# A change to a kernel

A Trainium2 kernel in Tile for eight cores. Each change is traced through the code before it is run; then its result is given, and at the end why.

## The inputs

From the reference program:

~~~python
kernel_name = 'mk_prb_d1_jaxref_r2_d10c29'
_drawn_inputs = setup_float32
def setup_float32(seed: int=0):
    np.random.seed(seed)
    _w = jnp.asarray
    def _L0_attn_setup():
        import jax, jax.numpy as jnp
        import numpy as np
        B, S, D, H = (4, 1024, 512, 16)
        HD = D // H
        key = jax.random.key(0)
        ks = jax.random.split(key, 5)
        s = 1.0 / np.sqrt(D)
        return {'x': jax.random.normal(ks[0], (B, S, D), dtype=jnp.float32), 'W_attn': jax.random.normal(ks[1], (D, 3 * D), dtype=jnp.float32) * s, 'b_attn': jnp.zeros((3 * D,), dtype=jnp.float32), 'W_proj': jax.random.normal(ks[2], (D, D), dtype=jnp.float32) * s, 'b_proj': jnp.zeros((D,), dtype=jnp.float32)}
    _L0_attn_in = _L0_attn_setup()
    def _L0_ffn_setup():
        import jax, jax.numpy as jnp
        import numpy as np
        BLOCK = 16
        _GRID = jnp.array([0.0, 0.5, 1.0, 1.5, 2.0, 3.0, 4.0, 6.0], dtype=jnp.float32)
        _MID = jnp.array([0.25, 0.75, 1.25, 1.75, 2.5, 3.5, 5.0], dtype=jnp.float32)
        def fp4_quant_dequant(x):
            shape = x.shape
            xb = x.reshape(shape[:-1] + (shape[-1] // BLOCK, BLOCK))
            scale = jnp.max(jnp.abs(xb), axis=-1, keepdims=True) / 6.0
            scale = jnp.maximum(scale, jnp.float32(1e-12))
            xn = xb / scale
            idx = jnp.searchsorted(_MID, jnp.abs(xn))
            q = _GRID[idx] * jnp.sign(xn) * scale
            return q.reshape(shape)
        def fp4_linear(x, w):
            xq = fp4_quant_dequant(x)
            wq = fp4_quant_dequant(w)
            return jnp.einsum('bsk,nk->bsn', xq, wq)
        key = jax.random.key(0)
        k1, k2, k3, k4 = jax.random.split(key, 4)
        H, I = (512, 1408)
        x = jax.random.normal(k1, (4, 2048, H), dtype=jnp.float32)
        w_gate = jax.random.normal(k2, (I, H), dtype=jnp.float32) * 0.02
        w_up = jax.random.normal(k3, (I, H), dtype=jnp.float32) * 0.02
        w_down = jax.random.normal(k4, (H, I), dtype=jnp.float32) * 0.02
        return {'x': x, 'w_gate': w_gate, 'w_up': w_up, 'w_down': w_down}
    _L0_ffn_in = _L0_ffn_setup()
    _d = {'L0_attn_x': _L0_attn_in['x'], 'L0_attn_W_attn': _L0_attn_in['W_attn'], 'L0_attn_b_attn': _L0_attn_in['b_attn'], 'L0_attn_W_proj': _L0_attn_in['W_proj'], 'L0_attn_b_proj': _L0_attn_in['b_proj'], 'L0_ffn_w_gate': _L0_ffn_in['w_gate'], 'L0_ffn_w_up': _L0_ffn_in['w_up'], 'L0_ffn_w_down': _L0_ffn_in['w_down']}
    _x0 = _d['L0_attn_x']
    _d['L0_attn_x'] = jax.random.normal(jax.random.fold_in(jax.random.key(0), 1), (8, 1024, 512), dtype=_x0.dtype)
    del _x0
    return _d
def setup_float32(seed=0):
    import zlib
    import numpy as np
    out = dict(_drawn_inputs(seed))
    spreads = {'L0_attn_b_attn': (0.0, 0.1), 'L0_attn_b_proj': (0.0, 0.1)}
    factors = {}
    for name, (base, spread) in spreads.items():
        noise = np.random.default_rng([zlib.crc32(name.encode()), seed]).standard_normal(out[name].shape)
        drawn = base * np.exp(spread * noise) if base else spread * noise
        out[name] = jnp.asarray(drawn.astype(out[name].dtype))
    for name, factor in factors.items():
        out[name] = (out[name] * factor).astype(out[name].dtype)
    return out
def setup_inputs():
    return {k: jnp.asarray(v).astype(jnp.bfloat16) for k, v in setup_float32(0).items()}
~~~

## The kernel

This version passes the check below.

~~~python
from contextlib import ExitStack
import concourse.bass as bass
from concourse import mybir
from concourse.libnrt import PhysicalAddress, get_dma_mask_from_physical, logical_to_physical_core_id
from concourse.masks import make_identity
BF = mybir.dt.bfloat16
F = mybir.dt.float32
F16 = mybir.dt.float16
I16 = mybir.dt.int16
I32 = mybir.dt.int32
A = mybir.AluOpType
ACT = mybir.ActivationFunctionType
X = mybir.AxisListType.X
S, D, H, HD, I = 1024, 512, 16, 32, 1408
NT = S // 128
SCALE = HD ** -0.5
SAFE = 110000.0
LIFT = 2.0**14
BITS9 = 1.5 * 2.0**32
RG = [list(range(8))]
def input_shard_spec():
    mesh = ("core_a", "core_b", "hbm")
    return {
        "L0_attn_x": (mesh, None, None),
        "L0_ffn_w_gate": (mesh, None),
        "L0_ffn_w_up": (mesh, None),
        "L0_ffn_w_down": (mesh, None),
    }
def quant_chain(nc, pool, src, dst, G, B, tag, floor=1e-12, off=False):
    N = G * 16 * B
    def v4(t, n=16):
        return t[:, : G * n * B].rearrange("p (g e b) -> p g e b", g=G, b=B)
    t0 = pool.tile([128, N], BF, name=f"q0{tag}")
    t1 = pool.tile([128, N], F16, name=f"q1{tag}")
    t2 = pool.tile([128, N], F16, name=f"q2{tag}")
    mm = pool.tile([128, N // 2], BF, name=f"q3{tag}")
    sc = pool.tile([128, G * B], BF, name=f"q4{tag}")
    rf = pool.tile([128, G * B], BF, name=f"q5{tag}")
    a = v4(t0)
    nc.vector.tensor_scalar(t0[:].bitcast(I16), src.bitcast(I16), 0x7FFF, None, op0=A.bitwise_and)
    yield
    m = v4(mm, 8)
    nc.vector.tensor_tensor(m, a[:, :, 0:8, :], a[:, :, 8:16, :], op=A.max)
    yield
    nc.vector.tensor_tensor(m[:, :, 0:4, :], m[:, :, 0:4, :], m[:, :, 4:8, :], op=A.max)
    nc.vector.tensor_tensor(m[:, :, 0:2, :], m[:, :, 0:2, :], m[:, :, 2:4, :], op=A.max)
    yield
    nc.vector.tensor_tensor(m[:, :, 0:1, :], m[:, :, 0:1, :], m[:, :, 1:2, :], op=A.max)
    s3 = sc[:].rearrange("p (g b) -> p g b", g=G)
    nc.vector.tensor_scalar(s3, m[:, :, 0, :], LIFT / 6.0, LIFT * floor, op0=A.mult, op1=A.max)
    with nc.allow_low_precision(reason="block scale reciprocal, rounded to bf16"):
        nc.vector.reciprocal(rf[:], sc[:])
    yield
    sb = s3[:, :, None, :].to_broadcast([128, G, 16, B])
    rb = rf[:].rearrange("p (g b) -> p g b", g=G)[:, :, None, :].to_broadcast([128, G, 16, B])
    srcv = src.rearrange("p (g e b) -> p g e b", g=G, b=B)
    nc.vector.tensor_tensor(v4(t1), srcv, rb, op=A.mult)
    yield
    nc.vector.tensor_scalar(t2[:].bitcast(I16), t1[:].bitcast(I16), BITS9, BITS9, op0=A.add, op1=A.subtract)
    yield
    eng = nc.gpsimd if off else nc.vector
    eng.tensor_tensor(dst.rearrange("p (g e b) -> p g e b", g=G, b=B), v4(t2), sb, op=A.mult)
    yield
def drain(gen):
    for _ in gen:
        pass
def kernel(tc, ins, outs):
    body(tc, ins, outs, force_slow=False)
def body(tc, ins, outs, force_slow):
    nc = tc.nc
    out = outs[0]
    x = ins["L0_attn_x"]
    es = ExitStack()
    with es:
        sb = es.enter_context(tc.sbuf_pool(name="sb", bufs=1))
        wallg = sb.tile([128, 8, 1408], BF, name="wallg")
        walld = sb.tile([128, 8, 704], BF, name="walld")
        xt = sb.tile([128, NT, 512], BF, name="xt")
        wpt = sb.tile([128, 4, 512], BF, name="wpt")
        xqT = sb.tile([128, 4, S], BF, name="xqT")
        qk = sb.tile([128, 8, S], BF, name="qk")
        vv = sb.tile([128, NT, H, 33], BF, name="vv")
        xc = sb.tile([128, NT, 512], F, name="xc")
        xn = sb.tile([128, NT, 512], BF, name="xn")
        sendg = sb.tile([128, 1408], BF, name="sendg")
        sendd = sb.tile([128, 704], BF, name="sendd")
        cb = sb.tile([128, 512], F, name="cb")
        flag = sb.tile([1, 1], I32, name="flag")
        wd = sb.tile([128, 704], BF, name="wd")
        wdp = sb.tile([128, 704], BF, name="wdp")
        wdq = sb.tile([128, 704], BF, name="wdq")
        ident = sb.tile([128, 128], BF, name="ident")
        dags = [nc.dram_tensor(f"ag{t}", [8, 128, 512], BF) for t in range(NT)]
        cc = es.enter_context(
            tc.collective(replica_groups=RG, shared_outs=[wallg[:], walld[:]] + [d[:] for d in dags], sems=NT + 2)
        )
        def tp(pool, dst, src, t0, t1, eng):
            for t in range(t0, t1, 2):
                pt = pool.tile([128, 4, 256], BF, name="pt")
                for u in range(2):
                    for kc in range(4):
                        nc.tensor.transpose(
                            pt[:, kc, 128 * u : 128 * u + 128], src[:, t + u, 128 * kc : 128 * kc + 128], ident[:]
                        )
                if eng is nc.scalar:
                    nc.scalar.copy(dst[:, :, 128 * t : 128 * t + 256], pt[:])
                else:
                    nc.vector.tensor_copy(dst[:, :, 128 * t : 128 * t + 256], pt[:])
        with (
            tc.manual_schedule(
                engines={
                    mybir.EngineType.PE,
                    mybir.EngineType.Activation,
                    mybir.EngineType.DVE,
                    mybir.EngineType.Pool,
                    mybir.EngineType.SP,
                }
            ),
            tc.sbuf_pool(name="pa", bufs=1) as pa,
            tc.psum_pool(name="ppa", bufs=3) as ppa,
        ):
            gu = pa.tile([128, 3, 512], BF, name="gu")
            wat = pa.tile([128, 4, 1536], BF, name="wat")
            brow = pa.tile([12, 128], BF, name="brow")
            bprow = pa.tile([1, 512], BF, name="bprow")
            nc.vector.memset(gu[64:128, 2, :], 0.0)
            xr = x[:, :, :].rearrange("o (t p) d -> p (o t) d", p=128)
            wg, wu = ins["L0_ffn_w_gate"], ins["L0_ffn_w_up"]
            wdn = ins["L0_ffn_w_down"]
            wsrc = ins["L0_attn_W_attn"][:, :].rearrange("(b kc el) n -> el b kc n", kc=4, el=4)
            nc.sync.dma_start(out=xt[:, 0:2, :], in_=xr[:, 0:2, :])
            nc.scalar.dma_start(out=xt[:, 2:4, :], in_=xr[:, 2:4, :])
            for el in range(4):
                eng = nc.scalar if el == 1 else nc.sync
                eng.dma_start(out=wat[32 * el : 32 * el + 32, :, 0:1024], in_=wsrc[el][:, :, 0:1024])
            nc.sync.dma_start(out=brow[:], in_=ins["L0_attn_b_attn"][:].rearrange("(c p) -> c p", p=128))
            nc.sync.dma_start(out=xt[:, 4:8, :], in_=xr[:, 4:8, :])
            nc.sync.dma_start(out=gu[:, 0, :], in_=wg[0:128, :])
            nc.sync.dma_start(out=gu[48:128, 1, :], in_=wu[0:80, :])
            nc.sync.dma_start(out=gu[0:48, 1, :], in_=wg[128:176, :])
            nc.sync.dma_start(out=gu[0:96, 2, :], in_=wu[80:176, :])
            for el in range(4):
                nc.sync.dma_start(out=wat[32 * el : 32 * el + 32, :, 1024:1536], in_=wsrc[el][:, :, 1024:1536])
            nc.sync.dma_start(out=wd[0:64, :], in_=wdn[:, 0:704])
            nc.sync.dma_start(out=wd[64:128, :], in_=wdn[:, 704:1408])
            nc.sync.dma_start(out=wpt[:], in_=ins["L0_attn_W_proj"][:, :].rearrange("(k p) n -> p k n", p=128))
            nc.sync.dma_start(out=bprow[:], in_=ins["L0_attn_b_proj"][:].rearrange("(o n) -> o n", o=1))
            make_identity(nc, ident[:])
            mhalf = pa.tile([128, NT], F, name="mhalf")
            nc.gpsimd.memset(mhalf[:], -0.5)
            ones = pa.tile([1, 128], BF, name="ones")
            nc.gpsimd.memset(ones[:], 1.0)
            blk = pa.tile([128, 4], BF, name="blk")
            nc.gpsimd.memset(blk[:], 0.0)
            for h in range(4):
                nc.gpsimd.memset(blk[32 * h : 32 * h + 32, h : h + 1], 1.0)
            nc.gpsimd.memset(vv[:, :, :, 32:33], 1.0)
            warm = pa.tile([128, 512], BF, name="warm")
            nc.vector.memset(warm[:], 0.0)
            st = pa.tile([128, NT, 6], F, name="st")
            ag = pa.tile([128, NT, 2], F, name="ag")
            rs = pa.tile([128, NT], F, name="rs")
            nb = pa.tile([128, NT], F, name="nb")
            xnT = pa.tile([128, 4, S], BF, name="xnT")
            def stats(t0, t1):
                for t in range(t0, t1):
                    nc.vector.bn_stats(st[:, t, :], xt[:, t, :])
                    nc.vector.bn_aggr(ag[:, t, :], st[:, t, :])
                nc.vector.tensor_scalar(rs[:, t0:t1], ag[:, t0:t1, 1], 1e-5, None, op0=A.add)
                nc.gpsimd.tensor_tensor(rs[:, t0:t1], rs[:, t0:t1], mhalf[:, t0:t1], op=A.pow)
            def offset(t0, t1):
                nc.vector.scalar_tensor_tensor(
                    nb[:, t0:t1], ag[:, t0:t1, 0], -1.0, rs[:, t0:t1], op0=A.mult, op1=A.mult
                )
            def apply(t, eng):
                o = xn[:, t, :].rearrange("p (e b) -> p b e", e=16)
                i = xt[:, t, :].rearrange("p (b e) -> p b e", e=16)
                if eng is nc.scalar:
                    nc.scalar.activation(o, i, ACT.Identity, scale=rs[:, t : t + 1], bias=nb[:, t : t + 1])
                else:
                    nc.vector.tensor_scalar(o, i, rs[:, t : t + 1], nb[:, t : t + 1], op0=A.mult, op1=A.add)
            bcol = pa.tile([128, 8], F, name="bcol")
            bvb = pa.tile([128, 4, 128], BF, name="bvb")
            wp = pa.tile([128, 1536], BF, name="wp")
            wq = pa.tile([128, 1536], BF, name="wq")
            for _ in range(10):
                ps = ppa.tile([128, 512], F, name="mm")
                nc.tensor.matmul(ps[:], warm[:, 0:128], warm[:], start=True, stop=True)
            nq = ppa.tile([128, 256], F, name="nq", bufs=1)
            sqs = [pa.tile([128, S], BF, name=f"sq{c}") for c in range(8)]
            def qk_chunk(c, hf):
                ps = ppa.tile([128, 512], F, name="mm")
                for kc in range(4):
                    nc.tensor.matmul(
                        ps[:],
                        wat[:, kc, 128 * c : 128 * c + 128],
                        xnT[:, kc, 512 * hf : 512 * hf + 512],
                        start=kc == 0,
                        stop=kc == 3,
                    )
                cs = slice(512 * hf, 512 * hf + 512)
                nc.scalar.activation(qk[:, c, cs], ps[:], ACT.Identity, bias=bcol[:, c : c + 1])
                nc.gpsimd.tensor_tensor(sqs[c][:, cs], qk[:, c, cs], qk[:, c, cs], op=A.mult)
            def norms(c, hf):
                for t in range(4 * hf, 4 * hf + 4):
                    j = 32 * c + 4 * t
                    nc.tensor.matmul(
                        nq[:, j : j + 4],
                        sqs[c][:, 128 * t : 128 * t + 128],
                        blk[:],
                        start=(c == 0 and t == 0),
                        stop=True,
                        skip_group_check=True,
                    )
            def v_tile(t):
                ps = ppa.tile([128, 512], F, name="mm")
                for kc in range(4):
                    nc.tensor.matmul(
                        ps[:],
                        xnT[:, kc, 128 * t : 128 * t + 128],
                        wat[:, kc, 1024:1536],
                        start=kc == 0,
                        stop=kc == 3,
                    )
                nc.scalar.copy(vv[:, t, :, 0:32], ps[:].rearrange("p (h d) -> p h d", d=32))
            def wcopy(k):
                nc.scalar.copy(
                    wp[:, 512 * k : 512 * k + 512].rearrange("p (e b) -> p b e", e=16),
                    gu[:, k, :].rearrange("p (b e) -> p b e", e=16),
                )
            def steps(gen, n):
                for _ in range(n):
                    next(gen, None)
            stats(0, 4)
            offset(0, 4)
            for t in range(4):
                apply(t, nc.vector if t % 2 else nc.scalar)
            tp(ppa, xnT, xn, 0, 2, nc.scalar)
            tp(ppa, xnT, xn, 2, 4, nc.vector)
            bps = ppa.tile([128, 12], BF, name="bps", bufs=1)
            nc.tensor.transpose(bps[:], brow[:], ident[0:12, 0:12])
            nc.vector.tensor_copy(bcol[:], bps[:, 0:8])
            nc.vector.tensor_copy(bvb[:], bps[:, 8:12, None].to_broadcast([128, 4, 128]))
            stats(4, 8)
            for c in range(4):
                qk_chunk(c, 0)
            wcopy(0)
            qk_chunk(4, 0)
            wcopy(1)
            wcopy(2)
            offset(4, 8)
            for t in range(4, 8):
                apply(t, nc.vector)
            qk_chunk(5, 0)
            qw = quant_chain(nc, pa, wp[:, 0:1536], wq[:, 0:1536], 3, 32, "w")
            steps(qw, 2)
            qk_chunk(6, 0)
            tp(ppa, xnT, xn, 4, 6, nc.scalar)
            qk_chunk(7, 0)
            tp(ppa, xnT, xn, 6, 8, nc.vector)
            drain(qw)
            qk_chunk(0, 1)
            norms(0, 0)
            nc.scalar.copy(
                wdp[:].rearrange("p (e b) -> p b e", e=16),
                wd[:].rearrange("p (b e) -> p b e", e=16),
            )
            for c in range(1, 6):
                qk_chunk(c, 1)
                norms(c, 0)
            for kp in range(2):
                pt = ppa.tile([128, 1024], BF, name="pt")
                for kk in range(2):
                    kc = 2 * kp + kk
                    for k in range(3):
                        n = 128 if k < 2 else 96
                        nc.tensor.transpose(
                            pt[:, 352 * kk + 128 * k : 352 * kk + 128 * k + n],
                            wq[0:n, 512 * k + 128 * kc : 512 * k + 128 * kc + 128],
                            ident[0:n, 0:n],
                        )
                nc.vector.tensor_copy(
                    sendg[:, 704 * kp : 704 * kp + 704].rearrange("p (k e b) -> p k e b", k=4, b=11),
                    pt[:, 0:704].rearrange("p (k b e) -> p k e b", k=4, b=11),
                )
            qk_chunk(6, 1)
            norms(6, 0)
            inc = cc.remote_dma_broadcast_einops(
                wallg[:], sendg[:], remote_sem=cc.sems[NT], repeat="R p f -> S p R f"
            )
            cc.wait_inc(cc.sems[NT], inc, acquire=[wallg[:]])
            qk_chunk(7, 1)
            norms(7, 0)
            for t in range(3):
                v_tile(t)
                for c in range(3 * t, min(8, 3 * t + 3)):
                    norms(c, 1)
            xq = pa.tile([128, 2, 512], BF, name="xq")
            qx = quant_chain(
                nc, pa, xn[:, 0:2, :].rearrange("p t d -> p (t d)"), xq[:].rearrange("p t d -> p (t d)"), 2, 32, "x"
            )
            steps(qx, 6)
            v_tile(3)
            v_tile(4)
            m2 = pa.tile([128, 2], BF, name="m2")
            nc.vector.tensor_reduce(m2[:], nq[:].rearrange("p (a n) -> p a n", a=2), axis=X, op=A.max)
            v_tile(5)
            mt = ppa.tile([1, 256], F, name="mm")
            nc.tensor.matmul(mt[:, 0:128], m2[:, 0:1], ident[:], start=True, stop=True)
            nc.tensor.matmul(mt[:, 128:256], m2[:, 1:2], ident[:], start=False, stop=True, skip_group_check=True)
            mx = pa.tile([1, 2], F, name="mx")
            nc.vector.tensor_reduce(mx[:], mt[:].rearrange("p (a n) -> p a n", a=2), axis=X, op=A.max)
            pr = pa.tile([1, 1], F, name="pr")
            nc.vector.tensor_tensor(pr[:], mx[:, 0:1], mx[:, 1:2], op=A.mult)
            nc.vector.tensor_scalar(flag[:], pr[:], -1.0 if force_slow else SAFE, None, op0=A.is_le)
            v_tile(6)
            cbp = ppa.tile([128, 512], F, name="mm")
            for c in range(4):
                nc.tensor.matmul(cbp[:], bvb[:, c, :], wpt[:, c, :], start=c == 0, stop=False)
            nc.tensor.matmul(cbp[:], ones[:], bprow[:], start=False, stop=True)
            nc.vector.tensor_copy(cb[:], cbp[:])
            drain(qx)
            v_tile(7)
            tp(ppa, xqT, xq, 0, 2, nc.vector)
        safe = nc.values_load(flag[0:1, 0:1], min_val=0, max_val=1)
        with tc.If(safe == 0):
            with tc.sbuf_pool(name="psl", bufs=1) as sl, tc.psum_pool(name="pps", bufs=1) as pps:
                ya = sl.tile([128, NT, 512], BF, name="ya")
                msk = sl.tile([128, 15, 128], BF, name="msk")
                nc.vector.memset(msk[:], 0.0)
                nc.gpsimd.affine_select(
                    msk[:], msk[:], pattern=[[-128, 15], [-1, 128]], compare_op=A.is_ge, fill=-1e37,
                    base=896, channel_multiplier=1,
                )
                with tc.For_i(0, NT, 1) as qt:
                    with tc.For_i(0, 4, 1) as c:
                        qs = sl.tile([128, 128], BF, name="qs")
                        nc.vector.tensor_copy(qs[:], qk[:, bass.ds(c, 1), bass.ds(qt * 128, 128)])
                        ks = sl.tile([128, S], BF, name="ks")
                        nc.vector.tensor_copy(ks[:], qk[:, bass.ds(c + 4, 1), :])
                        vs = sl.tile([128, NT, 4, 33], BF, name="vs")
                        nc.vector.tensor_copy(vs[:], vv[:, :, bass.ds(c * 4, 4), :])
                        ms = sl.tile([128, S], BF, name="ms")
                        nc.vector.tensor_copy(
                            ms[:].rearrange("p (a b) -> p a b", a=8), msk[:, bass.ds(7 - qt, 8), :]
                        )
                        y4 = sl.tile([128, 128], BF, name="y4")
                        for u in range(4):
                            sp = pps.tile([128, S], F, name="sp")
                            for k0 in (0, 512):
                                nc.tensor.matmul(
                                    sp[:, k0 : k0 + 512], qs[32 * u : 32 * u + 32, :],
                                    ks[32 * u : 32 * u + 32, k0 : k0 + 512], start=True, stop=True,
                                )
                            ss = sl.tile([128, S], F, name="ss")
                            nc.vector.tensor_tensor(ss[:], sp[:], ms[:], op=A.add)
                            nm = sl.tile([128, 1], F, name="nm")
                            nc.vector.tensor_reduce(nm[:], ss[:], axis=X, op=A.max)
                            nc.vector.tensor_scalar(nm[:], nm[:], -SCALE, None, op0=A.mult)
                            pb = sl.tile([128, S], BF, name="pb")
                            ls = sl.tile([128, 1], F, name="ls")
                            nc.scalar.activation(pb[:], ss[:], ACT.Exp, bias=nm[:], scale=SCALE, accum_out=ls[:])
                            ptp = pps.tile([128, S], BF, name="ptp")
                            for k in range(NT):
                                nc.tensor.transpose(
                                    ptp[:, 128 * k : 128 * k + 128], pb[:, 128 * k : 128 * k + 128], ident[:]
                                )
                            pts = sl.tile([128, S], BF, name="pts")
                            nc.vector.tensor_copy(pts[:], ptp[:])
                            yp = pps.tile([128, 32], F, name="yp")
                            for k in range(NT):
                                nc.tensor.matmul(
                                    yp[:], pts[:, 128 * k : 128 * k + 128], vs[:, k, u, 0:32],
                                    start=k == 0, stop=k == NT - 1,
                                )
                            nc.vector.reciprocal(ls[:], ls[:])
                            nc.vector.tensor_scalar(y4[:, 32 * u : 32 * u + 32], yp[:], ls[:], None, op0=A.mult)
                        nc.vector.tensor_copy(ya[:, bass.ds(qt, 1), bass.ds(c * 128, 128)], y4[:])
                with tc.For_i(0, NT, 1) as qt:
                    yr = sl.tile([128, 512], BF, name="yr")
                    nc.vector.tensor_copy(yr[:], ya[:, bass.ds(qt, 1), :])
                    ytp = pps.tile([128, 512], BF, name="ytp")
                    for kc in range(4):
                        nc.tensor.transpose(
                            ytp[:, 128 * kc : 128 * kc + 128], yr[:, 128 * kc : 128 * kc + 128], ident[:]
                        )
                    yts = sl.tile([128, 512], BF, name="yts")
                    nc.vector.tensor_copy(yts[:], ytp[:])
                    op = pps.tile([128, 512], F, name="op")
                    for kc in range(4):
                        nc.tensor.matmul(
                            op[:], yts[:, 128 * kc : 128 * kc + 128], wpt[:, kc, :], start=kc == 0, stop=kc == 3
                        )
                    nc.vector.tensor_tensor(
                        xt[:, bass.ds(qt, 1), :], xt[:, bass.ds(qt, 1), :], op[:, None, :], op=A.add
                    )
                nc.vector.memset(qk[:, 0:4, :], 0.0)
                nc.vector.memset(vv[:, :, :, 0:32], 0.0)
        pb2 = es.enter_context(tc.sbuf_pool(name="pb2", bufs=2))
        pp = es.enter_context(tc.psum_pool(name="pp", bufs=1))
        pid = nc.sync.partition_id()
        done = [0]
        ys = {}
        hTs = {}
        hbs = {}
        y_ready = set()
        xq_ready = {0, 1}
        def attention(tiles):
            t0, nt = tiles[0], len(tiles)
            q0, W = 128 * t0, 128 * nt
            nk = t0 + nt
            ya = pb2.tile([128, nt, 512], BF, name=f"ya{t0}", bufs=1)
            for j, t in enumerate(tiles):
                ys[t] = ya[:, j, :]
            steps = [(c, k) for c in range(4) for k in range(nk)]
            live = {}
            av = None
            LAG = 2
            for i in range(len(steps) + LAG):
                if i < len(steps):
                    c, k = steps[i]
                    lo = max(0, 128 * k - q0)
                    sp = pp.tile([128, 4, 512], F, name="sp")
                    for u in range(4):
                        nc.tensor.matmul(
                            sp[:, u, lo:W],
                            qk[32 * u : 32 * u + 32, 4 + c, 128 * k : 128 * k + 128],
                            qk[32 * u : 32 * u + 32, c, q0 + lo : q0 + W],
                            start=True,
                            stop=True,
                        )
                    pe = pb2.tile([128, 4, 384], BF, name="pe", bufs=4)
                    for u in (0, 2):
                        nc.scalar.activation(
                            pe[:, u : u + 2, lo:W], sp[:, u : u + 2, lo:W], ACT.Exp, scale=SCALE
                        )
                    if 128 * k >= q0:
                        nc.gpsimd.affine_select(
                            pe[:, :, lo : lo + 128], pe[:, :, lo : lo + 128], pattern=[[0, 4], [1, 128]],
                            compare_op=A.is_ge, fill=0.0, base=0, channel_multiplier=-1,
                        )
                    live[i] = pe
                    done[0] += W - lo + 160
                yield
                if i >= LAG:
                    c, k = steps[i - LAG]
                    pe = live.pop(i - LAG)
                    if k == 0:
                        av = pp.tile([128, 3, 4, 33], F, name="av")
                    for j in range(max(0, k - t0), nt):
                        for u in range(4):
                            nc.tensor.matmul(
                                av[:, j, u, :],
                                pe[:, u, 128 * j : 128 * j + 128],
                                vv[:, k, 4 * c + u, :],
                                start=(k == 0 and j == 0 and u == 0),
                                stop=True,
                                skip_group_check=True,
                            )
                    if k == nk - 1:
                        rl = pb2.tile([128, 3, 4], F, name="rl")
                        nc.vector.reciprocal(rl[:, 0:nt, :], av[:, 0:nt, :, 32])
                        nc.vector.tensor_tensor(
                            ya[:, :, 128 * c : 128 * c + 128].rearrange("p t (u d) -> p t u d", u=4),
                            av[:, 0:nt, :, 0:32],
                            rl[:, 0:nt, :, None].to_broadcast([128, nt, 4, 32]),
                            op=A.mult,
                        )
                        if c == 3:
                            y_ready.update(tiles)
                yield
        def gate_up(t):
            while t not in xq_ready:
                yield "blocked"
            hb = pb2.tile([128, 1408], BF, name="hb")
            hbs[t] = hb
            hv = hb[:].rearrange("p (f e b) -> p f e b", f=2, e=16)
            for g in range(4):
                gp = pp.tile([128, 352], F, name="gp")
                up = pp.tile([128, 352], F, name="up")
                for dst, o in ((gp, 0), (up, 176)):
                    for kc in range(4):
                        nc.tensor.matmul(
                            dst[:].rearrange("p (r n) -> p r n", r=2),
                            xqT[:, kc, 128 * t : 128 * t + 128],
                            wallg[:, 2 * g : 2 * g + 2, 352 * kc + o : 352 * kc + o + 176],
                            start=kc == 0,
                            stop=kc == 3,
                        )
                    if o == 0:
                        th = pb2.tile([128, 352], BF, name="th")
                        nc.scalar.activation(th[:], gp[:], ACT.Tanh, scale=0.5)
                        h1 = pb2.tile([128, 352], BF, name="h1")
                        nc.vector.scalar_tensor_tensor(h1[:], th[:], 1.0, gp[:], op0=A.add, op1=A.mult)
                        yield
                bo = 22 * (g % 2)
                nc.vector.tensor_tensor(
                    hv[:, g // 2, :, bo : bo + 22].rearrange("p e (r b) -> p e r b", r=2),
                    h1[:].rearrange("p (r e b) -> p e r b", r=2, e=16),
                    up[:].rearrange("p (r e b) -> p e r b", r=2, e=16),
                    op=A.mult,
                )
                yield
        def down(t, po, last):
            for c in range(11):
                nc.tensor.matmul(
                    po[:].rearrange("p (r n) -> p r n", r=8),
                    hTs[t][:, c, :],
                    walld[:, :, 64 * c : 64 * c + 64],
                    start=c == 0,
                    stop=last and c == 10,
                )
                if c % 3 == 2:
                    yield
        pending = []
        def send_out(t, po, batch=1):
            ot = pb2.tile([128, 512], BF, name="ot", bufs=4)
            nc.vector.tensor_tensor(ot[:], po[:], xc[:, t, :], op=A.add)
            pending.append((t, ot))
            if len(pending) < batch:
                return
            todo = pending[:]
            pending.clear()
            for arm in tc.SwitchCoreId([mybir.EngineType.Pool]):
                rank = arm.logical % 8
                root = logical_to_physical_core_id(arm.logical - rank, arm.node_id_4, trn_type="TRN2")
                mask = get_dma_mask_from_physical(int(arm) % 128, root)
                pa0 = PhysicalAddress.from_phys(root, node_id=arm.node_id_4)
                for tt, o in todo:
                    if rank == 0:
                        cc.wait_inc(cc.sems[tt], 80, acquire=[dags[tt][1:8]])
                    else:
                        cc.remote_dma(
                            dags[tt][rank],
                            o[:],
                            remote_sem=cc.sems[tt],
                            pid=pa0.pnc,
                            routing_id=pa0.rid,
                            dma_engine_mask=mask,
                        )
            with tc.If(pid == 0):
                for tt, o in todo:
                    nc.sync.dma_start(out=out[0, 128 * tt : 128 * tt + 128, :], in_=o[:])
                    nc.sync.dma_start(out=out[1:8, 128 * tt : 128 * tt + 128, :], in_=dags[tt][1:8])
        def y_transposed(t, bank="ms"):
            pt = pp.tile([128, 4, 128], BF, name=bank)
            for kc in range(4):
                nc.tensor.transpose(pt[:, kc, :], ys[t][:, 128 * kc : 128 * kc + 128], ident[:])
            yT = pb2.tile([128, 4, 128], BF, name="yT")
            nc.vector.tensor_copy(yT[:], pt[:])
            return yT
        def project(po, yT, first):
            for kc in range(4):
                nc.tensor.matmul(po[:], yT[:, kc, :], wpt[:, kc, :], start=first and kc == 0, stop=kc == 3)
        early = []
        def ffn_rest(t):
            hq = pb2.tile([128, 1408], BF, name="hq")
            yield from quant_chain(nc, pb2, hbs[t][:], hq[:], 2, 44, "h", floor=2e-12)
            hT = pb2.tile([128, 11, 128], BF, name="hT")
            for c0, c1 in ((0, 6), (6, 11)):
                pt = pp.tile([128, 6, 128], BF, name="ms")
                for c in range(c0, c1):
                    nc.tensor.transpose(pt[:, c - c0, :], hq[:, 128 * c : 128 * c + 128], ident[:])
                if c0:
                    nc.scalar.copy(hT[:, c0:c1, :], pt[:, 0 : c1 - c0, :])
                else:
                    nc.vector.tensor_copy(hT[:, c0:c1, :], pt[:, 0 : c1 - c0, :])
                yield
            hTs[t] = hT
            combined = t >= 4
            while combined and t not in y_ready:
                yield "blocked"
            if combined:
                yT = y_transposed(t)
                yield
            po = pp.tile([128, 512], F, name="ms")
            yield from down(t, po, not combined)
            if combined:
                project(po, yT, False)
                yield
                send_out(t, po)
            else:
                nc.vector.tensor_tensor(xc[:, t, :], xc[:, t, :], po[:], op=A.add)
                early.append(t)
            yield
        def quant_x(t):
            xq = pb2.tile([128, 2, 512], BF, name="xq2")
            yield from quant_chain(
                nc, pb2, xn[:, t : t + 2, :].rearrange("p t d -> p (t d)"), xq[:].rearrange("p t d -> p (t d)"),
                2, 32, "y",
            )
            pt = pp.tile([128, 4, 256], BF, name="ms")
            for u in range(2):
                for kc in range(4):
                    nc.tensor.transpose(
                        pt[:, kc, 128 * u : 128 * u + 128], xq[:, u, 128 * kc : 128 * kc + 128], ident[:]
                    )
            nc.vector.tensor_copy(xqT[:, :, 128 * t : 128 * t + 256], pt[:])
            xq_ready.update((t, t + 1))
            yield
        def residual(t):
            nc.gpsimd.tensor_tensor(xc[:, t, :], xt[:, t, :], cb[:], op=A.add)
        def down_weights():
            nc.scalar.copy(
                wdp[:].rearrange("p (e b) -> p b e", e=16), wd[:].rearrange("p (b e) -> p b e", e=16)
            )
            yield from quant_chain(nc, pb2, wdp[:], wdq[:], 1, 44, "d")
            pt = pp.tile([128, 384], BF, name="ms")
            for c in range(5):
                nc.tensor.transpose(pt[:, 64 * c : 64 * c + 64], wdq[0:64, 128 * c : 128 * c + 128], ident[0:64, 0:64])
            nc.tensor.transpose(pt[0:64, 320:384], wdq[0:64, 640:704], ident[0:64, 0:64])
            nc.vector.tensor_scalar(sendd[:, 0:320], pt[:, 0:320], 0.5, None, op0=A.mult)
            nc.vector.tensor_scalar(sendd[0:64, 320:384], pt[0:64, 320:384], 0.5, None, op0=A.mult)
            yield
            pt2 = pp.tile([128, 384], BF, name="ms")
            nc.tensor.transpose(pt2[64:128, 0:64], wdq[64:128, 0:64], ident[64:128, 64:128])
            for c in range(5):
                o = 64 + 128 * c
                nc.tensor.transpose(
                    pt2[:, 64 * c + 64 : 64 * c + 128], wdq[64:128, o : o + 128], ident[64:128, 64:128]
                )
            nc.vector.tensor_scalar(sendd[64:128, 320:384], pt2[64:128, 0:64], 0.5, None, op0=A.mult)
            nc.vector.tensor_scalar(sendd[:, 384:704], pt2[:, 64:384], 0.5, None, op0=A.mult)
            inc = cc.remote_dma_broadcast_einops(
                walld[:], sendd[:], remote_sem=cc.sems[NT + 1], repeat="R p f -> S p R f"
            )
            cc.wait_inc(cc.sems[NT + 1], inc, acquire=[walld[:]])
            yield
        def finish(t, bank0="ms", bank1="ms"):
            yT = y_transposed(t, bank0)
            yield
            po = pp.tile([128, 512], F, name=bank1)
            project(po, yT, True)
            yield
            send_out(t, po)
            yield
        def chain(*gens):
            for g in gens:
                yield from g()
        order = [0, 1, 2, 3, 5, 6, 7, 4]
        fa = chain(*[(lambda t=t: gate_up(t)) for t in order])
        def rest():
            work = [lambda: down_weights(), lambda: quant_x(2)]
            for n, t in enumerate(order):
                work.append(lambda t=t: ffn_rest(t))
                if n in (1, 2):
                    work.append(lambda t=2 * n + 2: quant_x(t))
            tail = [2, 3, 0, 1]
            while work or tail:
                if tail and tail[0] in y_ready:
                    t = tail.pop(0)
                    yield from finish(t, *{0: ("gp", "up"), 1: ("ms", "gp")}.get(t, ()))
                elif work:
                    yield from work.pop(0)()
                else:
                    yield "blocked"
        fb = rest()
        att = chain(lambda: attention([5, 6, 7]), lambda: attention([2, 3, 4]), lambda: attention([0, 1]))
        n_fa = 64
        n_fb = 9 + 4 * 14 + 4 * 15 + 27 + 6
        total = 0
        for t0, nt in ((5, 3), (2, 3), (0, 2)):
            for k in range(t0 + nt):
                total += 4 * (128 * nt - max(0, 128 * (k - t0)) + 160)
        da = db = i = 0
        more = True
        while more:
            more = next(att, "end") != "end"
            a_goal = min(n_fa, 9 + n_fa * done[0] / (0.95 * total))
            while da < a_goal:
                if next(fa, "end") in ("end", "blocked"):
                    break
                da += 1
            next(att, None)
            if 3 <= i < 3 + NT:
                residual(order[i - 3])
            i += 1
            b_goal = min(n_fb, n_fb * done[0] / (1.0 * total))
            while db < b_goal:
                if next(fb, "end") in ("end", "blocked"):
                    break
                db += 1
        drain(fa)
        drain(fb)
~~~

## The check

Each version is built for the chip and then run in the instruction-level simulator with its race detector on. The run must end, and the outputs must be finite and agree with the reference within bounds. A version can fail by a data race, a semaphore race, a deadlock, NaN or inf, wrong values, a read of memory that it has not written, or a refusal by the build. The simulator fills memory that was never written with NaN and refuses most reads of bytes that still belong to an earlier tile. Tile gives a tile its slot at its first write; tiles of one tag take their slots in the order in which the code first writes them, while other ready work may be reordered; a deadlock over slots is found when the kernel is built.

## Change 1, to the kernel above

~~~diff
--- before.py
+++ after.py
@@ -405,6 +405,8 @@
         hbs = {}
         y_ready = set()
         xq_ready = {0, 1}
+        hb_ready = set()
+        hq_done = set()
         def attention(tiles):
             t0, nt = tiles[0], len(tiles)
             q0, W = 128 * t0, 128 * nt
@@ -470,7 +472,7 @@
                             y_ready.update(tiles)
                 yield
         def gate_up(t):
-            while t not in xq_ready:
+            while t not in xq_ready or len(hbs) - len(hq_done) >= 2:
                 yield "blocked"
             hb = pb2.tile([128, 1408], BF, name="hb")
             hbs[t] = hb
@@ -500,6 +502,8 @@
                     up[:].rearrange("p (r e b) -> p e r b", r=2, e=16),
                     op=A.mult,
                 )
+                if g == 3:
+                    hb_ready.add(t)
                 yield
         def down(t, po, last):
             for c in range(11):
@@ -554,8 +558,11 @@
                 nc.tensor.matmul(po[:], yT[:, kc, :], wpt[:, kc, :], start=first and kc == 0, stop=kc == 3)
         early = []
         def ffn_rest(t):
+            while t not in hb_ready:
+                yield "blocked"
             hq = pb2.tile([128, 1408], BF, name="hq")
             yield from quant_chain(nc, pb2, hbs[t][:], hq[:], 2, 44, "h", floor=2e-12)
+            hq_done.add(t)
             hT = pb2.tile([128, 11, 128], BF, name="hT")
             for c0, c1 in ((0, 6), (6, 11)):
                 pt = pp.tile([128, 6, 128], BF, name="ms")
@@ -666,7 +673,7 @@
         more = True
         while more:
             more = next(att, "end") != "end"
-            a_goal = min(n_fa, 9 + n_fa * done[0] / (0.95 * total))
+            a_goal = min(n_fa, 9 + n_fa * done[0] / (1.0 * total))
             while da < a_goal:
                 if next(fa, "end") in ("end", "blocked"):
                     break
~~~

### Trace

1. The hunks in diff order.
 - Two Python sets, `hb_ready` and `hq_done`, are created. They touch no memory.
 - The entry test of `gate_up` gains `len(hbs) - len(hq_done) >= 2`. It governs when tag `hb` (two slots) is taken and when the `gp`/`up` matmuls are emitted.
 - `hb_ready.add(t)` follows the fourth `hv` write.
 - `ffn_rest` waits for `hb_ready`, and adds to `hq_done` after `quant_chain`.
 - The pacing constant of `a_goal` moves from 0.95 to 1.0.
 No operand, shape, bank, semaphore or DMA is altered.

2. Does each marker stand after the accesses it names? `hb_ready.add(t)` is under `if g == 3:`, below the last `nc.vector.tensor_tensor(hv[...])`. All four quarters of `hb` (`g // 2` in 0..1, `bo` 0 or 22) are therefore traced first. `hq_done.add(t)` runs when the generator resumes after the chain's seventh yield. The reads of `hb` are the `bitwise_and` and the `v4(t1)` multiply, both earlier. A third `hb` is thus first written only after the old slot's last reader is in the code, which closes the slot question.

3. Can the two generators block each other for ever? Suppose `gate_up` of order index m is held by the new test. Then m tiles are in `hbs`, all complete because `chain` is sequential, and at most m-2 are in `hq_done`. The next unfinished chain in `fb` is index m-2 or lower, whose `hb` is ready. The `xq` waits: `quant_x(2)` precedes every `ffn_rest`; `quant_x(4)` follows index 1 and serves index 4; `quant_x(6)` follows index 2 and serves index 5. Each needs only tiles already emitted. The `y_ready` wait stands after `hq_done.add(t)` of its own tile and is met by attention. No cycle.

4. `drain(fa)` runs before `drain(fb)` and ignores "blocked", so would an unfinished `fa` spin? The counts decide. `fa` yields 8 per tile, 64 in all, equal to `n_fa`. `fb` yields 9 + 3·8 + 4·13 + 4·15 + 4·3 = 157, against `n_fb` = 9 + 56 + 60 + 27 + 6 = 158, so the goal covers it. Attention work is 15872 + 9344 + 2816 = 28032 = `total`.

5. First trips by fb count. `down_weights` is 1-9, `quant_x(2)` 10-17, tile 0 is 18-30 with `hq_done` on call 25. Tile 1 marks at 38, tile 2 at 59, tile 3 at 80, then tile 5 at 93, tile 6 at 108 and tile 7 at 123. Index 2 is wanted at 16 fa yields, r = 0.109, fb goal 17; it waits to about r = 0.158. A blocked call does not raise `da`, and `while da < a_goal` catches up later.

6. Middle trip: index 5 is wanted at 40, r = 0.484, fb about 76; it needs 80, r about 0.506. Its `fb` side at 72 needs index 3 ready (32 yields), with the goal near 38. Index 6 is wanted at r = 0.61 with fb about 96, above 93.

7. Last trip: index 7 needs six markers, call 108, and is wanted at r = 0.734 with fb near 115. `ffn_rest(7)` waits for 56 fa yields, also near 0.73, and proceeds. `ffn_rest(4)` starts after 130 and waits for 64 yields, r = 0.859. Tiles 2, 3 and 4 become `y_ready` after about r = 0.90, so `finish(2)` cannot insert itself earlier. All 64 yields occur before attention ends; `drain(fa)` meets only the end. The spin suspicion closes.

8. Could late emission upset PSUM sharing? `finish(0)` borrows `gp` and `up`, `finish(1)` borrows `gp`, needing y tiles ready only when attention ends; step 7 has `fa` exhausted then. Inside `gate_up`, `gp` is consumed before the first yield. `ms` is used only by `fb`, which is sequential. Bank collisions are the hazard the Trainium skill describes for two engines on one bank and quadrant; these accesses keep the same tiles and the dependencies that Tile tracks.

9. Is `xc` still written before use? `residual(order[i - 3])` runs for i = 3..10, independent of `fb`, and `fb` is only delayed. Tile 0's add is near call 30, r about 0.19, i about 9; tile 0 was written at i = 3. Tile 1 follows at call 43, later still.

10. Weighing: every new wait is a trace-time gate and the remaining order satisfies it. The riskiest place is `drain(fa)` over a blocked generator; `b_goal`, reaching 158 for 157 yields, with the catching-up `while da < a_goal`, closes it. Forecast: the version passes.

Verdict before the run: it passes the check (chance of passing: 95 in 100).

### Result

The version passed the check.

## Why change 1 passed

A near version read memory that it had not written, or went out of bounds:

~~~text
concourse.bass_interp.WorkerFailure: Worker process crashed during simulation: 1 (exit code 1), 2 (exit code 1), 3 (exit code 1), 4 (exit code 1), 5 (exit code 1), 6 (exit code 1), 7 (exit code 1), 8 (exit code 1)
Worker 1 raised RuntimeError: Attempt to read data for sbuf tensor hb_3518 (id: 292) accessed memory that's potentially conflicting with
- hb_1915 (line 475, id: 228)
(The other workers' errors are in this exception's `raised`, and on stderr.)
~~~

From that version to this one:

~~~diff
--- before.py
+++ after.py
@@ -406,4 +406,6 @@
         y_ready = set()
         xq_ready = {0, 1}
+        hb_ready = set()
+        hq_done = set()
         def attention(tiles):
             t0, nt = tiles[0], len(tiles)
@@ -471,5 +473,5 @@
                 yield
         def gate_up(t):
-            while t not in xq_ready:
+            while t not in xq_ready or len(hbs) - len(hq_done) >= 2:
                 yield "blocked"
             hb = pb2.tile([128, 1408], BF, name="hb")
@@ -501,4 +503,6 @@
                     op=A.mult,
                 )
+                if g == 3:
+                    hb_ready.add(t)
                 yield
         def down(t, po, last):
@@ -555,6 +559,9 @@
         early = []
         def ffn_rest(t):
+            while t not in hb_ready:
+                yield "blocked"
             hq = pb2.tile([128, 1408], BF, name="hq")
             yield from quant_chain(nc, pb2, hbs[t][:], hq[:], 2, 44, "h", floor=2e-12)
+            hq_done.add(t)
             hT = pb2.tile([128, 11, 128], BF, name="hT")
             for c0, c1 in ((0, 6), (6, 11)):
~~~

The weak place is the pacing of `gate_up` against `ffn_rest`. The first read of `hb` in `quant_chain` covers the whole tile, so all four `hv` writes must stand before it in the code.

With 0.95 the numbers alone protected this. Tile 4 is last in `order`, and its `ffn_rest` starts at fb call 131. At `done[0]` = 23424, `b_goal` is 132.03 and the old `a_goal` is 65.3, capped at 64, so every `gate_up` call is already made. With 1.0, `a_goal` is 62.48 and `da` is 63. Call 131 would then read `hb` before the call that makes the `g == 3` write.

The near version has the 1.0 pacing without the guard. Its message, a read of `hb_3518` in bytes conflicting with `hb_1915`, fits that: likely tile 4's unwritten quarter over the earlier tile in that slot.

Here `while t not in hb_ready:` yields "blocked" until `hb_ready.add(t)`, which stands below the last `hv` write. At the next attention step, `done[0]` = 23968, `a_goal` passes 63 and the wait is met. The rule that a read must follow the writes of its bytes comes from the code and the check; the message shows it enforced.

On a chip. No chip run of this version is shown, and a pass in the simulator leaves that open.

The trace in hindsight. Steps 2 and 7 decided it: the marker stands after all four writes, and tile 4's reader waits for it. Step 7 is false in "waits for 64 yields, r = 0.859": the 64th call needs only `a_goal` above 63, so r above 0.844, and the first step beyond that is 23968/28032, about 0.855. Step 5 is off in the same way in "it waits to about r = 0.158": fb call 25 is made at 4512/28032, about 0.161, and `fa` is asked before `fb` in each round, so `gate_up` goes on only at 5056/28032, about 0.180.

Step 10 ranks `drain(fa)` over a blocked generator as the riskiest place. The near version shows instead the early read that the `hb_ready` wait prevents; the trace never asked what the 1.0 pacing would do without it. The pass settles the doubts about blocking and spinning for this build.

To carry over. When a change alters the pacing between two generators that emit a tile's writes and its reads, recompute at the last tile whether every write is emitted before the first read. Then find the explicit wait that holds if the pacing does not.
